# A change to a kernel

A Trainium2 kernel in Tile for eight cores. Each change is traced through the code before it is run; then its result is given, and at the end why.

## The reference

~~~python
import numpy as np
import jax
import jax.numpy as jnp
def _softmax(x, axis=-1):
    return jax.nn.softmax(x, axis=axis)
def _gelu(x):
    return jax.nn.gelu(x, approximate=True)
def _silu(x):
    return jax.nn.silu(x)
def _sigmoid(x):
    return jax.nn.sigmoid(x)
def _layernorm(x, axis=-1, eps=1e-5):
    m = jnp.mean(x, axis=axis, keepdims=True)
    v = jnp.var(x, axis=axis, keepdims=True)
    return (x - m) / jnp.sqrt(v + eps)
def _scatter_add(tgt, idx, src, axis=0):
    return tgt.at[idx].add(src)
def _segment_sum(src, seg, n):
    return jax.ops.segment_sum(src, seg, n)
kernel_name = 'mk_conv_seq_d2_conv_nchw256_8c8d96'
def setup_float32(seed: int = 0):
    np.random.seed(seed)
    _w = jnp.asarray
    def _rec_inputs():
        import jax
        import jax.numpy as jnp
        _gk = jax.random.key(0)
        x = -0.0002928 + 1 * jax.random.normal(jax.random.fold_in(_gk, 1), (4, 256, 64, 64), jnp.float32)
        return x
    x = _rec_inputs()
    def _L0_conv_setup():
        import jax, jax.numpy as jnp
        import numpy as np
        from jax import lax
        B, C, H, W = (4, 256, 64, 64)
        DN = ('NCHW', 'OIHW', 'NCHW')
        key = jax.random.key(0)
        k1, k2, k3, k4, k5 = jax.random.split(key, 5)
        x = jax.random.normal(k1, (B, C, H, W), dtype=jnp.float32)
        w1 = jax.random.normal(k2, (128, C, 7, 7), dtype=jnp.float32) * 0.02
        b1 = jax.random.normal(k3, (128,), dtype=jnp.float32) * 0.02
        w2 = jax.random.normal(k4, (49, 128, 1, 1), dtype=jnp.float32) * 0.02
        b2 = jax.random.normal(k5, (49,), dtype=jnp.float32) * 0.02
        return {'x': x, 'w1': w1, 'b1': b1, 'w2': w2, 'b2': b2}
    _L0_conv_all = _L0_conv_setup()
    _L0_conv_in = {k: v for k, v in _L0_conv_all.items() if k in ('w1', 'b1', 'w2', 'b2', )}
    del _L0_conv_all
    def _L1_conv_setup():
        import jax, jax.numpy as jnp
        import numpy as np
        EPS = 1e-05
        def _conv(x, w, stride=1, pad=0):
            return jax.lax.conv_general_dilated(x, w, window_strides=(stride, stride), padding=[(pad, pad), (pad, pad)], dimension_numbers=('NCHW', 'OIHW', 'NCHW'))
        def _bn_train(x, gamma, beta):
            mean = x.mean(axis=(0, 2, 3), keepdims=True)
            var = x.var(axis=(0, 2, 3), keepdims=True)
            xn = (x - mean) * jax.lax.rsqrt(var + EPS)
            return gamma[None, :, None, None] * xn + beta[None, :, None, None]
        key = jax.random.key(0)
        ks = jax.random.split(key, 4)
        N, Cin, H, W = (32, 256, 56, 56)
        mid = 64
        return {'x': jax.random.normal(ks[0], (N, Cin, H, W), jnp.float32), 'w1': jax.random.normal(ks[1], (mid, Cin, 1, 1), jnp.float32), 'g1': jnp.ones((mid,), jnp.float32), 'b1': jnp.zeros((mid,), jnp.float32), 'w2': jax.random.normal(ks[2], (mid, mid, 3, 3), jnp.float32), 'g2': jnp.ones((mid,), jnp.float32), 'b2': jnp.zeros((mid,), jnp.float32), 'w3': jax.random.normal(ks[3], (4 * mid, mid, 1, 1), jnp.float32), 'g3': jnp.ones((4 * mid,), jnp.float32), 'b3': jnp.zeros((4 * mid,), jnp.float32)}
    _L1_conv_all = _L1_conv_setup()
    _L1_conv_in = {k: v for k, v in _L1_conv_all.items() if k in ('w1', 'g1', 'b1', 'w2', 'g2', 'b2', 'w3', 'g3', 'b3', )}
    del _L1_conv_all
    return {
        "x": x,
        "L0_conv_w1": _L0_conv_in["w1"],
        "L0_conv_b1": _L0_conv_in["b1"],
        "L0_conv_w2": _L0_conv_in["w2"],
        "L0_conv_b2": _L0_conv_in["b2"],
        "L1_conv_w1": _L1_conv_in["w1"],
        "L1_conv_g1": _L1_conv_in["g1"],
        "L1_conv_b1": _L1_conv_in["b1"],
        "L1_conv_w2": _L1_conv_in["w2"],
        "L1_conv_g2": _L1_conv_in["g2"],
        "L1_conv_b2": _L1_conv_in["b2"],
        "L1_conv_w3": _L1_conv_in["w3"],
        "L1_conv_g3": _L1_conv_in["g3"],
        "L1_conv_b3": _L1_conv_in["b3"],
    }
def reference_float32(x, L0_conv_w1, L0_conv_b1, L0_conv_w2, L0_conv_b2, L1_conv_w1, L1_conv_g1, L1_conv_b1, L1_conv_w2, L1_conv_g2, L1_conv_b2, L1_conv_w3, L1_conv_g3, L1_conv_b3):
    import jax
    import jax.numpy as jnp
    def _L0_conv_ref(x, w1, b1, w2, b2):
        import jax, jax.numpy as jnp
        import numpy as np
        from jax import lax
        B, C, H, W = (4, 256, 64, 64)
        DN = ('NCHW', 'OIHW', 'NCHW')
        k = lax.conv_general_dilated(x, w1, window_strides=(1, 1), padding=[(6, 6), (6, 6)], rhs_dilation=(2, 2), dimension_numbers=DN) + b1[None, :, None, None]
        k = lax.conv_general_dilated(k, w2, window_strides=(1, 1), padding=[(0, 0), (0, 0)], dimension_numbers=DN) + b2[None, :, None, None]
        attn = jax.nn.softmax(k, axis=1)
        xp = jnp.pad(x, ((0, 0), (0, 0), (6, 6), (6, 6)))
        shifts = jnp.stack([xp[:, :, 2 * u:2 * u + x.shape[2], 2 * v:2 * v + x.shape[3]] for u in range(7) for v in range(7)], axis=1)
        return jnp.einsum('bkchw,bkhw->bchw', shifts, attn)
    def _L1_conv_ref(x, w1, g1, b1, w2, g2, b2, w3, g3, b3):
        import jax, jax.numpy as jnp
        import numpy as np
        EPS = 1e-05
        def _conv(x, w, stride=1, pad=0):
            return jax.lax.conv_general_dilated(x, w, window_strides=(stride, stride), padding=[(pad, pad), (pad, pad)], dimension_numbers=('NCHW', 'OIHW', 'NCHW'))
        def _bn_train(x, gamma, beta):
            mean = x.mean(axis=(0, 2, 3), keepdims=True)
            var = x.var(axis=(0, 2, 3), keepdims=True)
            xn = (x - mean) * jax.lax.rsqrt(var + EPS)
            return gamma[None, :, None, None] * xn + beta[None, :, None, None]
        residual = x
        h = jax.nn.relu(_bn_train(_conv(x, w1, 1, 0), g1, b1))
        h = jax.nn.relu(_bn_train(_conv(h, w2, 1, 1), g2, b2))
        h = _bn_train(_conv(h, w3, 1, 0), g3, b3)
        return jax.nn.relu(h + residual)
    def _gn(v, G=32, eps=1e-5):
        B_, C_, H_, W_ = v.shape
        g = v.reshape(B_, G, C_ // G, H_, W_)
        m = jnp.mean(g, axis=(2, 3, 4), keepdims=True)
        s = jnp.var(g, axis=(2, 3, 4), keepdims=True)
        return ((g - m) / jnp.sqrt(s + eps)).reshape(v.shape)
    def _ln_c(v, eps=1e-6):
        m = jnp.mean(v, axis=1, keepdims=True)
        s = jnp.var(v, axis=1, keepdims=True)
        return (v - m) / jnp.sqrt(s + eps)
    def _ln_t(v, eps=1e-5):
        m = jnp.mean(v, axis=-1, keepdims=True)
        s = jnp.var(v, axis=-1, keepdims=True)
        return (v - m) / jnp.sqrt(s + eps)
    def _to_tokens(v):
        B_, C_, H_, W_ = v.shape
        return v.reshape(B_, C_, H_ * W_).transpose(0, 2, 1)
    def _from_tokens(t, like):
        B_, C_, H_, W_ = like.shape
        return t.transpose(0, 2, 1).reshape(B_, C_, H_, W_)
    x = _L0_conv_ref(x, L0_conv_w1, L0_conv_b1, L0_conv_w2, L0_conv_b2)
    x = _L1_conv_ref(x, L1_conv_w1, L1_conv_g1, L1_conv_b1, L1_conv_w2, L1_conv_g2, L1_conv_b2, L1_conv_w3, L1_conv_g3, L1_conv_b3)
    return x
_drawn_inputs = setup_float32
def setup_float32(seed=0):
    import zlib
    import numpy as np
    out = dict(_drawn_inputs(seed))
    spreads = {'L1_conv_g1': (1.0, 0.2),
     'L1_conv_b1': (0.0, 0.1),
     'L1_conv_g2': (1.0, 0.2),
     'L1_conv_b2': (0.0, 0.1),
     'L1_conv_g3': (1.0, 0.2),
     'L1_conv_b3': (0.0, 0.1)}
    factors = {'L0_conv_b1': 8.0}
    for name, (base, spread) in spreads.items():
        noise = np.random.default_rng([zlib.crc32(name.encode()), seed]).standard_normal(out[name].shape)
        drawn = base * np.exp(spread * noise) if base else spread * noise
        out[name] = jnp.asarray(drawn.astype(out[name].dtype))
    for name, factor in factors.items():
        out[name] = (out[name] * factor).astype(out[name].dtype)
    return out
def setup_inputs():
    return {k: jnp.asarray(v).astype(jnp.bfloat16) for k, v in setup_float32(0).items()}
def reference(**inputs):
    out = reference_float32(**{k: v.astype(jnp.float32) for k, v in inputs.items()})
    return jax.tree.map(lambda v: v.astype(jnp.bfloat16), out)
~~~

## The kernel

This version passes the check below. Parts that the changes do not touch are left out, as marked.

~~~python
from contextlib import ExitStack
import ml_dtypes
import numpy as np
from concourse import bass, mybir
from concourse.kernels.custom_comms.operand import get_peer_info
from concourse.libnrt import ArmIdentity
BF = mybir.dt.bfloat16
F32 = mybir.dt.float32
ALU = mybir.AluOpType
ACT = mybir.ActivationFunctionType
ET = mybir.EngineType
AX = mybir.AxisListType
EPS = 1e-5
PAIRS = [((1, 1), (1, 2)), ((2, 1), (2, 2)), ((1, 3), (2, 3)), ((3, 1), (3, 2)), ((3, 3),)]
NT = {1: 4, 2: 4, 3: 3}
BOTH, TOP, BOT = 0, 1, 2
PHASE = {
    (0, 0): [(0, BOTH), (1, BOTH)],
    (0, 1): [(0, BOT), (1, BOT), (2, BOTH)],
    (1, 0): [(1, BOTH), (3, BOTH)],
    (1, 1): [(1, BOT), (2, BOT), (3, BOT), (4, BOTH)],
}
def input_shard_spec():
    return {"x": (("core_a", "core_b"), None, None, None)}
def _consts():
    bf = ml_dtypes.bfloat16
# ... lines 27 to 45 left out
    f2 = np.tile(np.eye(64, dtype=np.float32), (2, 2))
# ... lines 47 to 50 left out
    for r in range(8):
        for m in range(2):
            n = 1 / 8 if m == 0 else 1 / 16384
            sel3[4 * r + 2 * m, 3 * m], sel3[4 * r + 2 * m, 3 * m + 1] = n, -n
            sel3[4 * r + 2 * m + 1, 3 * m + 2] = n
# ... lines 56 to 58 left out
    hm[1, :64, 1] = 0
    return cb, cf, zsel[:49].reshape(49, -1).astype(bf), hm
def kernel(tc, ins, outs):
    nc = tc.nc
    out = outs[0]
    es = ExitStack()
    cb_np, cf_np, z_np, hm_np = _consts()
    cb_d = nc.inline_tensor(cb_np, name="cbf")
    cf_d = nc.inline_tensor(cf_np, name="cf32")
    z_d = nc.inline_tensor(z_np, name="zsel")
    hm_d = nc.inline_tensor(hm_np, name="hmask")
    by_logical = {ArmIdentity(k, n=128).logical: ArmIdentity(k, n=128) for k in range(128)}
    pid = nc.partition_id()
    half = pid % 2
    pp = es.enter_context(tc.sbuf_pool(name="persist", bufs=1))
    R = [pp.tile([128, 8, 512], BF, name=f"recv{k}") for k in range(8)]
    ev = [pp.tile([16 if i < 2 else 32, 128], F32, name=f"every{i}") for i in range(3)]
    EH = [pp.tile([128, 64], F32, name=f"eh{i}") for i in range(2)]
    cc = es.enter_context(
        tc.collective(
            replica_groups=[list(range(8))],
            shared_outs=[t[:] for t in (*R, *ev, *EH)],
            sems=12,
        )
    )
    sem_st, sem_halo, sem_r = cc.sems[0:3], cc.sems[3], cc.sems[4:12]
    cb = pp.tile([128, 128 + 32 + 147], BF, name="cb")
    cf = pp.tile([128, 256 + 9], F32, name="cf")
    zs = pp.tile([49, 8, 15, 32], BF, name="zs")
    hmask = pp.tile([128, 2], F32, name="hmask_t")
    ident = cb[:, 0:128]
    mask = cb[:, 128:160].rearrange("p (a b) -> p a b", a=2)
    fold = cb[:, 160:307].rearrange("p (a b) -> p a b", a=3)
    identf, foldf, selp, sel3 = cf[:, 0:128], cf[:, 128:256], cf[:, 256:259], cf[:, 259:265]
    xT = pp.tile([128, 4, 6, 256], BF, name="xT")
    w2T = pp.tile([128, 64], BF, name="w2T")
    w2Tp = pp.tile([128, 128], BF, name="w2Tp")
    bcol = pp.tile([128, 1], F32, name="bcol")
    w1cT = pp.tile([128, 2, 64], BF, name="w1cT")
    w3T = pp.tile([128, 256], BF, name="w3T")
    w3d = pp.tile([128, 2, 2, 64], BF, name="w3d")
    dgG = pp.tile([128, 2, 128], BF, name="dgG")
    w3s = pp.tile([128, 2, 2, 128], BF, name="w3s")
    w3z = pp.tile([128, 2, 256], BF, name="w3z")
    WB = pp.tile([128, 2, 3, 128], BF, name="WB")
    gb = pp.tile([128, 8], F32, name="gb")
    wp = es.enter_context(tc.sbuf_pool(name="wpool", bufs=2))
    dp = es.enter_context(tc.sbuf_pool(name="dpool", bufs=1))
    ps = es.enter_context(tc.psum_pool(name="ps", bufs=1))
    psB = es.enter_context(tc.psum_pool(name="psB", bufs=3))
    def bank(name, dt=F32):
        return psB.tile([128, 512 if dt == F32 else 1024], dt, name=name, tag="b")
    acc = {}
    wz = pp.tile([128, 512], BF, name="wz")
    epst = pp.tile([128, 1], F32, name="epst")
    def warm(n):
        b = bank("warm")
        for _ in range(n):
            nc.tensor.matmul(b[:], wz[:, 0:128], wz[:], start=True, stop=True)
    early_cm = tc.sbuf_pool(name="early", bufs=1)
    ep = early_cm.__enter__()
    xr = ep.tile([128, 2, 44, 64], BF, name="xr")
    ras = [[dp.tile([128, 11, 2, 76], BF, name=f"ra{a}_{m}") for a in range(3)] for m in range(2)]
    xc = ep.tile([128, 4, 24, 32], BF, name="xc")
    ms = tc.manual_schedule(engines={ET.PE, ET.DVE, ET.Activation, ET.SP})
    ms.__enter__()
    for h in range(2):
        nc.vector.memset(xr[:, :, 38 * h : 38 * h + 6, :], 0.0)
    for t in ras[0] + ras[1]:
        nc.gpsimd.memset(t[:, :, :, 0:6], 0.0)
        nc.gpsimd.memset(t[:, :, :, 70:76], 0.0)
    for r in (0, 23):
        nc.gpsimd.memset(xc[:, :, r, :], 0.0)
    x = ins["x"]
    def load_x(m):
        nc.sync.dma_start(
            out=xr[:, m, bass.ds(6 - 6 * half, 38), :],
            in_=x[0, m * 128 : m * 128 + 128, bass.ds(half * 26, 38), :],
        )
    w1d = ins["L0_conv_w1"]
    w1t = [ep.tile([128, 128, 49], BF, name="w1raw", bufs=2) for _ in range(2)]
    def load_w1(m, c0, c1):
        nc.sync.dma_start(
            out=w1t[m][:, c0:c1].rearrange("o c t -> o (c t)"),
            in_=w1d[:, m * 128 + c0 : m * 128 + c1].rearrange("o c u v -> o (c u v)"),
        )
    w2raw = ep.tile([49, 128], BF, name="w2raw")
    b1c = ep.tile([128, 1], BF, name="b1c")
    b2c = ep.tile([128, 1], BF, name="b2c")
    nc.vector.memset(wz[:], 0.0)
    nc.vector.memset(epst[:], EPS)
    nc.vector.memset(w2T[:], 0.0)
    nc.vector.memset(w2Tp[:], 0.0)
# ... lines 152 to 158 left out
    load_w1(1, 0, 128)
    nc.sync.dma_start(out=b1c[:], in_=ins["L0_conv_b1"].rearrange("(o a) -> o a", a=1))
    nc.sync.dma_start(out=b2c[64:113, :], in_=ins["L0_conv_b2"].rearrange("(o a) -> o a", a=1))
    nc.sync.dma_start(out=zs[:].rearrange("p a b c -> p (a b c)"), in_=z_d[:, :])
    nc.sync.dma_start(out=cf[:], in_=cf_d[:, :])
    nc.sync.dma_start(out=hmask[:], in_=hm_d[bass.ds(half, 1), :, :].rearrange("a p c -> p (a c)"))
    w1c = ep.tile([64, 256], BF, name="w1c")
    nc.sync.dma_start(out=w1c[:], in_=ins["L1_conv_w1"].rearrange("o c a b -> o (c a b)"))
    w2c = ep.tile([64, 64, 9], BF, name="w2c")
    nc.sync.dma_start(
        out=w2c[:].rearrange("o i t -> o (i t)"), in_=ins["L1_conv_w2"].rearrange("o i a b -> o (i a b)")
    )
    w3c = ep.tile([128, 2, 64], BF, name="w3c")
    nc.sync.dma_start(out=w3c[:], in_=ins["L1_conv_w3"].rearrange("(m o) c a b -> o m (c a b)", m=2))
    gbr = ep.tile([128, 8], BF, name="gbr")
    for i, nm in enumerate(("g1", "b1", "g2", "b2")):
        for h in range(2):
            nc.sync.dma_start(
                out=gbr[h * 64 : h * 64 + 64, i : i + 1],
                in_=ins["L1_conv_" + nm].rearrange("(o a) -> o a", a=1),
            )
    for i, nm in enumerate(("g3", "b3")):
        nc.sync.dma_start(
            out=gbr[:, 4 + 2 * i : 6 + 2 * i], in_=ins["L1_conv_" + nm].rearrange("(m o) -> o m", m=2)
        )
    nc.gpsimd.memset(WB[:], 0.0)
    nc.gpsimd.memset(w3z[:], 0.0)
    dummy = ep.tile([128, 1], F32, name="dummy")
    nc.scalar.copy(dummy[:], epst[:])
    warm(9)
    pw = bank("pw2", BF)
    nc.tensor.transpose(pw[:, 0:49], w2raw[:, :], ident[0:49, 0:49])
    warm(12)
    nc.vector.tensor_copy(w2T[:, 0:49], pw[:, 0:49])
    nc.vector.tensor_copy(w2Tp[:, 64:113], pw[:, 0:49])
    def make_bias():
        pb = bank("pbias")
        nc.tensor.matmul(pb[:, 0:1], w2Tp[:], b1c[:], start=True, stop=True)
        nc.vector.tensor_tensor(bcol[:], pb[:, 0:1], b2c[:], ALU.add)
    W = {}
    G = {}
    def fuse(m, groups=range(7)):
        if groups[0] == 0:
            W[m] = wp.tile([128, 49, 64], BF, name="W")
            nc.gpsimd.memset(W[m][:, :, 49:64], 0.0)
        w = W[m]
        for t0 in (8 * g for g in groups):
            n = min(8, 49 - t0)
            if m == 0 and t0 >= 24:
                b = ps.tile([128, 512], F32, name="pfuse0", tag=f"acc{t0 // 8 - 2}")
            elif m == 1 and t0 % 16:
                b = ps.tile([128, 512], F32, name="pfuse1", tag=f"acc{3 + t0 // 16 % 2}")
            else:
                b = bank("pfuse")
            for t in range(n):
                nc.tensor.matmul(
                    b[:, t * 64 : t * 64 + 49], w1t[m][:, :, t0 + t], w2T[:, 0:49], start=True, stop=True
                )
            dst = w[:, t0 : t0 + n, 0:49]
            src = b[:, 0 : n * 64].rearrange("p (t k) -> p t k", k=64)[:, :, 0:49]
            if (t0 // 8) % 2:
                nc.vector.tensor_copy(dst, src)
            else:
                nc.scalar.copy(dst, src)
    def fuse_sums(m, part):
        w = W[m] if part == 0 else G[m][0]
        wv = w[:].rearrange("p (u v) k -> p u v k", u=7)
        if part == 0:
            g12 = wp.tile([128, 4, 3, 64], BF, name="G12")
            G[m] = (w, g12)
            for mu in range(4):
                nc.vector.tensor_tensor(g12[:, mu], wv[:, 2 * mu, 0:6:2], wv[:, 2 * mu, 1:6:2], ALU.add)
            W[m] = lambda a, b, mu, mv: (
                wv[:, 2 * mu, 2 * mv] if b == 1 else (wv[:, 2 * mu, 6] if mv == 3 else g12[:, mu, mv])
            )
            return
        g12 = G[m][1]
        wu2 = wp.tile([128, 3, 7, 64], BF, name="WU2")
        g32 = wp.tile([128, 3, 3, 64], BF, name="G32")
        g22 = wp.tile([128, 3, 3, 64], BF, name="G22")
        for mu in range(3):
            nc.vector.tensor_tensor(wu2[:, mu], wv[:, 2 * mu], wv[:, 2 * mu + 1], ALU.add)
        for mu in range(3):
            nc.vector.tensor_tensor(g22[:, mu], wu2[:, mu, 0:6:2], wu2[:, mu, 1:6:2], ALU.add)
        for mu in range(3):
            nc.vector.tensor_tensor(
                g32[:, mu], wv[:, 2 * mu + 1, 0:6:2], wv[:, 2 * mu + 1, 1:6:2], ALU.add
            )
        def g(a, b, mu, mv):
            if a == 2:
                if mu == 3:
                    return g(1, b, 3, mv)
                if b == 2:
                    return g22[:, mu, mv] if mv < 3 else wu2[:, mu, 6]
                return wu2[:, mu, 2 * mv + (b == 3)]
            u = 2 * mu + (a == 3)
            if b == 2:
                if mv == 3:
                    return wv[:, u, 6]
                return (g12 if a == 1 else g32)[:, mu, mv]
            return wv[:, u, 2 * mv + (b == 3)]
        W[m] = g
    D = {}
    def rows(m, a):
        xm = xr[:, m].rearrange("p (i f) w -> p i f w", f=4)
        t = ras[m][a - 1]
        if a == 1:
            nc.vector.tensor_tensor(t[:, :, :, 6:70], xm[:, :, 0:2, :], xm[:, :, 2:4, :], ALU.subtract)
        elif a == 2:
            nc.scalar.copy(t[:, :, :, 6:70], xm[:, :, 2:4, :])
        else:
            nc.vector.tensor_tensor(
                t[:, 0:10, :, 6:70], xm[:, 1:11, 0:2, :], xm[:, 0:10, 2:4, :], ALU.subtract
            )
    def cols(m, a, b):
        d = dp.tile([128, 11, 4, 19], BF, name=f"D{a}{b}" + (f"_{m}" if 3 in (a, b) else ""))
        n = 11 if a < 3 else 10
        src = ras[m][a - 1][:, 0:n].rearrange("p i h w -> p (i h) w").rearrange("p g (j f) -> p g f j", f=4)
        dst = d[:, 0:n].rearrange("p i (h w) j -> p (i h) w j", h=2)
        def tap(off, cnt=19):
            return src[:, :, off % 4 : off % 4 + 2, off // 4 : off // 4 + cnt]
        if b == 1:
            nc.vector.tensor_tensor(dst, tap(0), tap(2), ALU.subtract)
        else:
            nc.vector.tensor_tensor(dst[:, :, :, 0:18], tap(4, 18), tap(2, 18), ALU.subtract)
        D[m, a, b] = d
    def moving(m, a, b, mu, mv):
        if b != 2:
            return D[m, a, b][:, mu : mu + 8, :, mv : mv + 16]
        v = ras[m][a - 1][:].rearrange("p i h (j f) -> p (i h) f j", f=4)
        return v[:, 2 * mu : 2 * mu + 16, 2:4, mv : mv + 16]
    def compact(m):
        xm = xr[:, m].rearrange("p (r h) (w f) -> p r h f w", h=2, f=2)
        xcv = xc[:].rearrange("p (h f) r w -> p h f r w", h=2)
        for h in range(2):
            nc.gpsimd.tensor_copy(
                xcv[:, h, :, 1:23, :].rearrange("p f r w -> p r f w"), xm[:, :, h, :, :]
            )
    def make_xT(m, cs=range(4)):
        for c in cs:
# ... lines 299 to 307 left out
            if c % 2:
                nc.vector.tensor_copy(dst, src)
            else:
                nc.scalar.copy(dst, src)
    def accv(k, h, b):
        v = acc[k][h * 64 : h * 64 + 64, :]
        if b == 2:
            return v.rearrange("p (g f j) -> p g f j", f=2, j=16)
        return v.rearrange("p (i c j) -> p i c j", c=4, j=16)
    def conv(m, k, lo=0, hi=None):
        if k not in acc:
            acc[k] = ps.tile([128, 512], F32, name=f"acc{k}", tag=f"acc{k}")
        pr = PAIRS[k]
        if len(pr) == 2:
# ... lines 322 to 325 left out
            for i in range(max(len(s0), len(s1))):
                seq += s0[i : i + 1] + s1[i : i + 1]
        else:
            s = [(pr[0], mu, mv) for mu in range(3) for mv in range(3)]
            seq = [(i % 2, p, mu, mv) for i, (p, mu, mv) in enumerate(s)]
        last = {h: max(i for i, q in enumerate(seq) if q[0] == h) for h in range(2)}
        seen = set()
        for i, (h, (a, b), mu, mv) in enumerate(seq):
            if not lo <= i < (len(seq) if hi is None else hi):
                seen.add(h)
                continue
            nc.tensor.matmul(
                accv(k, h, b),
                W[m](a, b, mu, mv),
                moving(m, a, b, mu, mv),
                start=(m == 0 and h not in seen),
                stop=(m == 1 and i == last[h]),
            )
            seen.add(h)
    rows(0, 1)
    rows(0, 2)
# ... lines 347 to 351 left out
    conv(0, 0)
    ms.__exit__(None, None, None)
    pe_only = es.enter_context(ExitStack())
    pe_only.enter_context(tc.manual_schedule(engines={ET.PE}))
    conv(0, 1)
    rows(1, 1)
# ... lines 358 to 373 left out
    rows(1, 3)
    nc.vector.tensor_copy(gb[:], gbr[:])
    pw1 = bank("pw1c", BF)
    for m in range(2):
        nc.tensor.transpose(pw1[:, m * 64 : m * 64 + 64], w1c[:, m * 128 : m * 128 + 128], ident[0:64, 0:64])
    nc.scalar.copy(w1cT[:].rearrange("p m o -> p (m o)"), pw1[:, 0:128])
    w2d = ep.tile([64, 9, 2, 64], BF, name="w2d")
    for h in range(2):
        nc.gpsimd.tensor_copy(w2d[:, :, h, :], w2c[:].rearrange("o i t -> o t i"))
    pw2 = bank("pw2c", BF)
    for t in range(9):
        nc.tensor.transpose(
            pw2[:, t * 64 : t * 64 + 64], w2d[:, t].rearrange("o h i -> o (h i)"), ident[0:64, 0:64]
        )
    tv = pw2[:, 0:576].rearrange("p (y x o) -> p y x o", y=3, x=3)
    nc.vector.tensor_copy(WB[0:64, 0, :, 0:64], tv[0:64, 1])
    nc.vector.tensor_copy(WB[0:64, 0, :, 64:128], tv[0:64, 0])
    nc.vector.tensor_copy(WB[0:64, 1, :, 64:128], tv[0:64, 2])
    nc.vector.tensor_copy(WB[64:128, 0, :, 0:64], tv[64:128, 0])
    nc.vector.tensor_copy(WB[64:128, 1, :, 0:64], tv[64:128, 2])
    nc.vector.tensor_copy(WB[64:128, 1, :, 64:128], tv[64:128, 1])
    for h in range(2):
        nc.gpsimd.tensor_copy(w3d[:, :, h, :], w3c[:])
    pw3 = bank("pw3c", BF)
    for m in range(2):
        nc.tensor.transpose(
            pw3[:, m * 128 : m * 128 + 128], w3d[:, m].rearrange("o h c -> o (h c)"), ident
        )
    nc.scalar.copy(w3T[:], pw3[:, 0:256])
    for h in range(2):
        nc.gpsimd.tensor_copy(w3z[64 * h : 64 * h + 64, h, :], w3T[64 * h : 64 * h + 64, :])
    nc.gpsimd.memset(w3s[:], 0.0)
    for m in range(2):
        nc.gpsimd.tensor_scalar(dgG[:, m], ident, gb[:, 4 + m : 5 + m], None, ALU.mult)
    early_cm.__exit__(None, None, None)
    lp = es.enter_context(tc.sbuf_pool(name="late", bufs=1, reuse_waits="tile"))
    A = [lp.tile([128, 3, 2, 4, 4, 32], BF, name=f"A{f}") for f in range(2)]
    Y = lp.tile([128, 2, 32, 64], BF, name="Y")
    S = lp.tile([128, 17, 66], BF, name="S")
    nc.gpsimd.memset(S[:, :, 0:1], 0.0)
    nc.gpsimd.memset(S[:, :, 65:66], 0.0)
    P = {}
    def evacP(k):
        p = lp.tile([128, 512], BF, name=f"P{k}")
        if k == 1:
            nc.scalar.activation(p[:], acc[k][:], ACT.Identity, bias=bcol[:])
        else:
            nc.scalar.copy(p[:], acc[k][:])
        P[k] = p
    AT = {}
    SM = {}
    def phaseL(fh, fw):
        L = bank("L")
        lst = PHASE[fh, fw]
        for t in range(4):
            for i, (k, f) in enumerate(lst):
                nc.tensor.matmul(
                    L[:, t * 49 : t * 49 + 49],
                    P[k][:, t * 128 : t * 128 + 128],
                    fold[:, f],
                    start=(t == 0 and i == 0),
                    stop=(i == len(lst) - 1),
                    skip_group_check=True,
                )
        Lv = L[:, 0:196].rearrange("p (t k) -> p t k", t=4)
        mx = lp.tile([128, 4], F32, name="mx", bufs=2)
        nc.vector.tensor_reduce(mx[:], Lv, axis=AX.X, op=ALU.max, negate=True)
        e = lp.tile([128, 4, 49], F32, name="e", bufs=2)
        sm = lp.tile([128, 4], F32, name="sm", bufs=2)
        for t in range(4):
            nc.scalar.activation(
                e[:, t], Lv[:, t], ACT.Exp, bias=mx[:, t : t + 1], accum_out=sm[:, t : t + 1]
            )
        SM[fh, fw] = (e, sm)
    def phaseN(fh, fw):
        e, sm = SM[fh, fw]
        nc.vector.reciprocal(sm[:], sm[:])
        at = lp.tile([128, 4, 49], BF, name="at", bufs=2)
        nc.vector.tensor_tensor(at[:], e[:], sm[:].unsqueeze(2).to_broadcast([128, 4, 49]), ALU.mult)
        AT[fh, fw] = at
    def phaseT(fh, fw):
        at = AT[fh, fw]
        pt = bank("pat", BF)
        for t in range(4):
            nc.tensor.transpose(pt[0:49, t * 128 : t * 128 + 128], at[:, t, :], ident)
        aT = lp.tile([49, 8, 4, 16], BF, name="aT", bufs=2)
        nc.scalar.copy(aT[:].rearrange("p a b c -> p (a b c)"), pt[0:49, 0:512])
        AT[fh, fw] = aT
    def phaseG(fh, fw, bs=(1, 0, 2)):
        aT = AT[fh, fw]
        for b in bs:
            rhs_ok = [rh for rh in range(2) if (2 * rh + fh, b) not in ((0, 2), (3, 0))]
            G = bank("G")
            Gv = G[:].rearrange("p (r t c j s) -> p r t c j s", r=2, t=4, c=4, j=4)
            av = aT[:].rearrange("p (t r) c (j s) -> p r t c s j", r=2, s=4)
            for rh in rhs_ok:
                r = 2 * rh + fh
                for s4 in range(4):
                    s = 2 * s4 + fw
                    ri = 4 * (b - 1) - r + 7
                    nc.tensor.matmul(
                        Gv[:, rh, :, :, :, s4],
                        zs[0:49, s, ri : ri + 4, :].rearrange("p a b -> p (a b)"),
                        av[:, rh, :, :, s4, :],
                        start=True,
                        stop=True,
                        skip_group_check=True,
                    )
            r0, r1 = rhs_ok[0], rhs_ok[-1] + 1
            n = (r1 - r0) * 16
            nc.vector.tensor_tensor(
                A[fh][:, b, r0:r1].rearrange("p r t c (w f) -> p f (r t c) w", f=2)[:, fw],
                G[:, r0 * 256 : r1 * 256].rearrange("p (g w) -> p g w", w=16),
                mask[:, fw].unsqueeze(1).to_broadcast([128, n, 16]),
                ALU.mult,
            )
    HX = ps.tile([128, 512], F32, name="HX", tag="acc0")
    HZ = ps.tile([128, 512], F32, name="HZ", tag="acc1")
    def conv1(dst, hp, row, i0, n, p0, first):
        for m in range(2):
            nc.tensor.matmul(
                dst[hp * 64 : hp * 64 + 64, p0 * 64 : (p0 + n) * 64],
                w1cT[:, m, :],
                Y[:, m].rearrange("p (i f) w -> p i f w", f=4)[:, i0 : i0 + n, row, :],
                start=(m == 0 and first),
                stop=(m == 1),
                skip_group_check=True,
            )
    def involute(fh, parts=((0, 0, 0), (1, 0, 1), (0, 1, 0), (1, 1, 1))):
        for m, tp, on_act in parts:
# ... lines 504 to 566 left out
    mt.enter_context(tc.manual_schedule(engines={ET.PE, ET.DVE, ET.Activation}))
# ... lines 568 to 598 left out
    pe_only.enter_context(tc.manual_schedule(engines={ET.PE}))
    def small(n, cols, name):
        return lp.tile([n, cols], F32, name=name)
    def stats_exchange(i, st, ncol, fold_m):
        pr = bank(f"prow{i}")
        nc.tensor.matmul(pr[0:ncol, 0:128], st[:, 0:ncol], fold_m, start=True, stop=True)
        row = small(ncol, 128, f"row{i}")
        nc.vector.tensor_copy(row[:], pr[0:ncol, 0:128])
        inc = cc.remote_dma_broadcast_einops(
            ev[i][:], row[:], remote_sem=sem_st[i], repeat="R s f -> S (R s) f"
        )
        return inc
    def bn_local(i, tiles):
        bs = lp.tile([128, len(tiles), 6], F32, name=f"bs{i}")
        for j, t in enumerate(tiles):
            nc.vector.bn_stats(bs[:, j], t)
        return bn_finish(i, bs)
    def bn_finish(i, bs):
        st = small(128, 2, f"st{i}")
        nc.vector.bn_aggr(st[:], bs[:].rearrange("p a b -> p (a b)"))
        nc.vector.scalar_tensor_tensor(st[:, 1:2], st[:, 0:1], st[:, 0:1], st[:, 1:2], ALU.mult, ALU.add)
        return st
    def bn_affine(i):
        pg = bank(f"pg{i}")
        nc.tensor.matmul(pg[:, 0:3], ev[i][:], selp[0:16, :], start=True, stop=True)
        v = small(128, 1, f"v{i}")
        sc = small(128, 1, f"sc{i}")
        bi = small(128, 1, f"bi{i}")
        nc.vector.tensor_scalar(v[:], pg[:, 1:2], pg[:, 0:1], pg[:, 2:3], ALU.mult, ALU.add)
        nc.scalar.activation(v[:], v[:], ACT.Abs_reciprocal_sqrt, bias=epst[:])
        nc.vector.tensor_tensor(sc[:], v[:], gb[:, 2 * i : 2 * i + 1], ALU.mult)
        nc.vector.tensor_scalar(bi[:], pg[:, 1:2], sc[:], gb[:, 2 * i + 1 : 2 * i + 2], ALU.mult, ALU.add)
        return sc, bi
# ... lines 632 to 635 left out
        info = get_peer_info(arm.pa, peer.pa)
# ... lines 637 to 652 left out
    warm(5)
    cc.wait_inc(sem_st[0], inc0, acquire=[ev[0][:]])
    cc.wait_inc(sem_halo, 32, acquire=[e[:] for e in EH])
    sc, bi = bn_affine(0)
    warm(4)
    xv = HX[:].rearrange("p (i w) -> p i w", i=8)
    zv = HZ[:].rearrange("p (i w) -> p i w", i=8)
    def aff(dst, src, on):
        nc.vector.tensor_scalar(dst, src, sc[on], bi[on], ALU.mult, ALU.add)
        nc.vector.tensor_scalar(dst, dst, 0.0, None, ALU.max)
# ... lines 663 to 674 left out
    for n, (j0, nj) in enumerate(((0, 8), (8, 4), (12, 4))):
        c2 = ps.tile([128, 512], F32, name=f"C2_{n}", tag=f"acc{2 + n}")
        for i in range(6):
            bl, dx = i // 3, i % 3
            nc.tensor.matmul(
                c2[:, 0 : nj * 64],
                WB[:, bl, dx, :],
# ... lines 682 to 685 left out
        C2.append(c2[:, 0 : nj * 64])
    warm(4)
    bs1 = lp.tile([128, 4, 6], F32, name="bs1")
    for j, t in enumerate((C2[0][:, 0:256], C2[0][:, 256:512], C2[1], C2[2])):
        nc.vector.bn_stats(bs1[:, j], t)
    st = small(128, 2, "st1")
    nc.vector.bn_aggr(st[:], bs1[:].rearrange("p a b -> p (a b)"))
    nc.vector.scalar_tensor_tensor(st[:, 1:2], st[:, 0:1], st[:, 0:1], st[:, 1:2], ALU.mult, ALU.add)
    inc1 = stats_exchange(1, st, 2, foldf)
    warm(5)
    cc.wait_inc(sem_st[1], inc1, acquire=[ev[1][:]])
    sc, bi = bn_affine(1)
    warm(6)
    H2 = []
    hs = small(128, 4, "hs")
    for q in range(4):
        h2 = lp.tile([128, 256], BF, name=f"H2_{q}")
        src = C2[0][:, 256 * q : 256 * q + 256] if q < 2 else C2[q - 1]
        if q >= 2:
            tmp = lp.tile([128, 256], F32, name="h2tmp", bufs=2)
            nc.vector.tensor_scalar(tmp[:], src, sc[:], bi[:], ALU.mult, ALU.add)
            nc.vector.tensor_scalar(h2[:], tmp[:], 0.0, 0.0, ALU.max, ALU.add, accum_out=hs[:, q : q + 1])
        else:
            nc.scalar.activation(h2[:], src, ACT.Relu, bias=bi[:], scale=sc[:], accum_out=hs[:, q : q + 1])
        H2.append(h2)
    cnt = [0]
    slots = [("acc0", ps), ("acc1", ps), ("b", psB), ("b", psB), ("b", psB), ("acc2", ps), ("acc3", ps), ("acc4", ps)]
    def conv3(m, q, tag=None):
        tg, pool = slots[cnt[0] % 8]
        cnt[0] += 1
        t = pool.tile([128, 512], F32, name="c3", tag=tg)
        for par in range(2):
            nc.tensor.matmul(
                t[:].rearrange("p (j r w) -> p r j w", r=2, w=64)[:, par],
                w3z[:, par, m * 128 : m * 128 + 128],
                H2[q][:],
                start=(par == 0),
                stop=True,
                skip_group_check=True,
            )
        return t
    bs3 = lp.tile([128, 4, 6], F32, name="bs3")
    sq3 = small(128, 4, "sq3")
    st3 = small(128, 4, "st3")
    hst = small(128, 1, "hst")
    hsb = lp.tile([128, 2], BF, name="hsb")
    nc.vector.tensor_reduce(hst[:], hs[:], axis=AX.X, op=ALU.add)
    nc.vector.tensor_copy(hsb[:, 0:1], hst[:])
    nc.vector.tensor_tensor(hsb[:, 1:2], hst[:], hsb[:, 0:1], ALU.subtract)
    for n, q in enumerate((0, 2, 1, 3)):
# ... lines 736 to 738 left out
        junk = lp.tile([128, 512], BF, name="junk", bufs=2)
        nc.scalar.activation(junk[:], t[:], ACT.Square, accum_out=sq3[:, q : q + 1])
    pm = bank("pm")
    for i in range(2):
        nc.tensor.matmul(pm[:, 0:1], w3T[:, 128:256], hsb[:, i : i + 1], start=(i == 0), stop=(i == 1))
    warm(2)
    nc.vector.tensor_copy(st3[:, 2:3], pm[:, 0:1])
    nc.vector.bn_aggr(st3[:, 0:2], bs3[:].rearrange("p a b -> p (a b)"))
    nc.vector.scalar_tensor_tensor(
        st3[:, 1:2], st3[:, 0:1], st3[:, 0:1], st3[:, 1:2], ALU.mult, ALU.add
    )
    nc.vector.tensor_reduce(st3[:, 3:4], sq3[:], axis=AX.X, op=ALU.add)
    FT = {}
    def preload(k):
        m, q = k // 4, k % 4
        FT[k] = (
            ps.tile([128, 512], F32, name=f"FT{k}", tag=f"acc{k}")
            if k < 5
            else psB.tile([128, 512], F32, name=f"FT{k}", tag="b")
        )
        nc.tensor.matmul(
            FT[k][:],
            ident,
            Y[:, m, 8 * q : 8 * q + 8, :].rearrange("p h w -> p (h w)"),
            start=True,
            stop=False,
            skip_group_check=True,
        )
    preload(0)
    preload(1)
    inc2 = stats_exchange(2, st3, 4, identf)
    for k in range(2, 5):
        preload(k)
    warm(5)
    cc.wait_inc(sem_st[2], inc2, acquire=[ev[2][:]])
    pg = bank("pg3")
    nc.tensor.matmul(pg[:, 0:6], ev[2][:], sel3[0:32, :], start=True, stop=True)
    sc3 = small(128, 2, "sc3")
    bi3 = small(128, 2, "bi3")
    v3 = small(128, 2, "v3")
    dg = lp.tile([128, 2, 128], BF, name="dg")
    pw3s = bank("pw3s")
    for m in range(2):
        c = slice(m, m + 1)
        g = [pg[:, 3 * m + i : 3 * m + i + 1] for i in range(3)]
        nc.vector.tensor_scalar(v3[:, c], g[1], g[0], g[2], ALU.mult, ALU.add)
        nc.scalar.activation(v3[:, c], v3[:, c], ACT.Abs_reciprocal_sqrt, bias=epst[:])
        nc.vector.tensor_scalar(dg[:, m], dgG[:, m], v3[:, c], None, ALU.mult)
        nc.tensor.matmul(
            pw3s[:, m * 128 : m * 128 + 128],
            w3d[:, m].rearrange("o h c -> o (h c)"),
            dg[:, m],
            start=True,
            stop=True,
            skip_group_check=True,
        )
    for m in range(2):
        c = slice(m, m + 1)
        for h in range(2):
            nc.vector.tensor_copy(
                w3s[64 * h : 64 * h + 64, m, h], pw3s[64 * h : 64 * h + 64, m * 128 : m * 128 + 128]
            )
        nc.vector.tensor_tensor(sc3[:, c], v3[:, c], gb[:, 4 + m : 5 + m], ALU.mult)
        nc.vector.tensor_scalar(
            bi3[:, c], pg[:, 3 * m + 1 : 3 * m + 2], sc3[:, c], gb[:, 6 + m : 7 + m], ALU.mult, ALU.add
        )
    F = [lp.tile([128, 512], BF, name=f"F{k}") for k in range(8)]
    for k in range(8):
        m, q = k // 4, k % 4
        if k > 4:
            preload(k)
        for par in range(2):
            nc.tensor.matmul(
                FT[k][:].rearrange("p (j r w) -> p r j w", r=2, w=64)[:, par],
                w3s[:, m, par],
                H2[q][:],
                start=False,
                stop=True,
                skip_group_check=True,
            )
        if k % 2:
            nc.vector.tensor_scalar(F[k][:], FT[k][:], bi3[:, m : m + 1], 0.0, ALU.add, ALU.max)
        else:
            nc.scalar.activation(F[k][:], FT[k][:], ACT.Relu, bias=bi3[:, m : m + 1])
    def dst(r, k):
        m, q = k // 4, k % 4
        h = 32 * (r % 2) + 8 * q
        return out[r // 2, 128 * m : 128 * m + 128, h : h + 8, :].rearrange("c h w -> c (h w)")
    for arm in tc.SwitchCoreId([ET.Pool, ET.SP, ET.Activation], n=128):
        r = arm.logical % 8
        if r == 0:
            for k in range(5):
                nc.sync.dma_start(out=dst(0, k), in_=F[k][:])
            for k in range(5, 8):
                nc.scalar.dma_start(out=dst(0, k), in_=F[k][:])
            n = sum(
                bin(get_peer_info(by_logical[arm.logical + i].pa, arm.pa).peer_dma_mask).count("1")
                for i in range(1, 8)
            )
            for k in range(8):
                cc.wait_inc(sem_r[k], n, acquire=[R[k][:]])
                for i in range(1, 8):
                    eng = nc.sync if k == 0 or (7 * k + i) % 2 else nc.scalar
                    eng.dma_start(out=dst(i, k), in_=R[k][:, i, :])
        else:
            peer = by_logical[arm.logical - r]
            info = get_peer_info(arm.pa, peer.pa)
            for k in range(8):
                cc.remote_dma(
                    R[k][:, r, :],
                    F[k][:],
                    remote_sem=sem_r[k],
                    pid=info.peer_pid,
                    routing_id=info.peer_routing_id,
                    dma_engine_mask=info.peer_dma_mask,
                )
    es.close()
~~~

## The check

Each version is built for the chip and then run in the instruction-level simulator with its race detector on. The run must end, and the outputs must be finite and agree with the reference within bounds. A version can fail by a data race, a semaphore race, a deadlock, NaN or inf, wrong values, a read of memory that it has not written, or a refusal by the build. The simulator fills memory that was never written with NaN and refuses most reads of bytes that still belong to an earlier tile. Tile gives a tile its slot at its first write; tiles of one tag take their slots in the order in which the code first writes them, while other ready work may be reordered; a deadlock over slots is found when the kernel is built.

## Change 1, to the kernel above

~~~diff
--- before.py
+++ after.py
@@ -71,17 +71,17 @@
     pid = nc.partition_id()
     half = pid % 2
     pp = es.enter_context(tc.sbuf_pool(name="persist", bufs=1))
-    R = [pp.tile([128, 8, 512], BF, name=f"recv{k}") for k in range(8)]
+    R = [pp.tile([128, 8, 512 * n], BF, name=f"recv{k}") for k, n in enumerate((1, 1, 2, 4))]
     ev = [pp.tile([16 if i < 2 else 32, 128], F32, name=f"every{i}") for i in range(3)]
     EH = [pp.tile([128, 64], F32, name=f"eh{i}") for i in range(2)]
     cc = es.enter_context(
         tc.collective(
             replica_groups=[list(range(8))],
             shared_outs=[t[:] for t in (*R, *ev, *EH)],
-            sems=12,
+            sems=8,
         )
     )
-    sem_st, sem_halo, sem_r = cc.sems[0:3], cc.sems[3], cc.sems[4:12]
+    sem_st, sem_halo, sem_r = cc.sems[0:3], cc.sems[3], cc.sems[4:8]
     cb = pp.tile([128, 128 + 32 + 147], BF, name="cb")
     cf = pp.tile([128, 256 + 9], F32, name="cf")
     zs = pp.tile([49, 8, 15, 32], BF, name="zs")
@@ -96,9 +96,8 @@
     bcol = pp.tile([128, 1], F32, name="bcol")
     w1cT = pp.tile([128, 2, 64], BF, name="w1cT")
     w3T = pp.tile([128, 256], BF, name="w3T")
-    w3d = pp.tile([128, 2, 2, 64], BF, name="w3d")
     dgG = pp.tile([128, 2, 128], BF, name="dgG")
-    w3s = pp.tile([128, 2, 2, 128], BF, name="w3s")
+    w3dz = pp.tile([128, 2, 2, 128], BF, name="w3dz")
     w3z = pp.tile([128, 2, 256], BF, name="w3z")
     WB = pp.tile([128, 2, 3, 128], BF, name="WB")
     gb = pp.tile([128, 8], F32, name="gb")
@@ -393,6 +392,9 @@
     nc.vector.tensor_copy(WB[64:128, 1, :, 0:64], tv[64:128, 2])
     nc.vector.tensor_copy(WB[64:128, 1, :, 64:128], tv[64:128, 1])
     for h in range(2):
+        nc.gpsimd.tensor_copy(w3dz[:, :, h, 64 * h : 64 * h + 64], w3c[:])
+    w3d = ep.tile([128, 2, 2, 64], BF, name="w3d")
+    for h in range(2):
         nc.gpsimd.tensor_copy(w3d[:, :, h, :], w3c[:])
     pw3 = bank("pw3c", BF)
     for m in range(2):
@@ -402,7 +404,7 @@
     nc.scalar.copy(w3T[:], pw3[:, 0:256])
     for h in range(2):
         nc.gpsimd.tensor_copy(w3z[64 * h : 64 * h + 64, h, :], w3T[64 * h : 64 * h + 64, :])
-    nc.gpsimd.memset(w3s[:], 0.0)
+    nc.gpsimd.memset(w3dz[:], 0.0)
     for m in range(2):
         nc.gpsimd.tensor_scalar(dgG[:, m], ident, gb[:, 4 + m : 5 + m], None, ALU.mult)
     early_cm.__exit__(None, None, None)
@@ -764,7 +766,21 @@
             stop=False,
             skip_group_check=True,
         )
-    preload(0)
+    pe_only.close()
+    fs = es.enter_context(ExitStack())
+    fs.enter_context(tc.manual_schedule(engines={ET.PE, ET.DVE, ET.Activation}))
+    def c3mm(k, lhs, start):
+        for par in range(2):
+            nc.tensor.matmul(
+                FT[k][:].rearrange("p (j r w) -> p r j w", r=2, w=64)[:, par],
+                lhs[:, par],
+                H2[k % 4][:],
+                start=(start and par == 0),
+                stop=True,
+                skip_group_check=True,
+            )
+    FT[0] = ps.tile([128, 512], F32, name="FT0", tag="acc0")
+    c3mm(0, w3z[:, :, 0:128], True)
     preload(1)
     inc2 = stats_exchange(2, st3, 4, identf)
     for k in range(2, 5):
@@ -773,83 +789,105 @@
     cc.wait_inc(sem_st[2], inc2, acquire=[ev[2][:]])
     pg = bank("pg3")
     nc.tensor.matmul(pg[:, 0:6], ev[2][:], sel3[0:32, :], start=True, stop=True)
+    warm(4)
     sc3 = small(128, 2, "sc3")
     bi3 = small(128, 2, "bi3")
     v3 = small(128, 2, "v3")
     dg = lp.tile([128, 2, 128], BF, name="dg")
+    w3s = [lp.tile([128, 2, 128], BF, name=f"w3s{m}") for m in range(2)]
+    F = [lp.tile([128, 512], BF, name=f"F{k}") for k in range(8)]
     pw3s = bank("pw3s")
-    for m in range(2):
+    def w3scale(m):
+        nc.scalar.activation(dg[:, m], dgG[:, m], ACT.Identity, scale=v3[:, m : m + 1])
+        for par in range(2):
+            nc.tensor.matmul(
+                pw3s[:, par * 128 : par * 128 + 128],
+                w3dz[:, m, par],
+                dg[:, m],
+                start=True,
+                stop=True,
+                skip_group_check=True,
+            )
+        nc.scalar.copy(w3s[m][:].rearrange("p a b -> p (a b)"), pw3s[:, 0:256])
+    def make_sc(m):
         c = slice(m, m + 1)
-        g = [pg[:, 3 * m + i : 3 * m + i + 1] for i in range(3)]
-        nc.vector.tensor_scalar(v3[:, c], g[1], g[0], g[2], ALU.mult, ALU.add)
-        nc.scalar.activation(v3[:, c], v3[:, c], ACT.Abs_reciprocal_sqrt, bias=epst[:])
-        nc.vector.tensor_scalar(dg[:, m], dgG[:, m], v3[:, c], None, ALU.mult)
-        nc.tensor.matmul(
-            pw3s[:, m * 128 : m * 128 + 128],
-            w3d[:, m].rearrange("o h c -> o (h c)"),
-            dg[:, m],
-            start=True,
-            stop=True,
-            skip_group_check=True,
-        )
-    for m in range(2):
+        nc.vector.tensor_tensor(sc3[:, c], v3[:, c], gb[:, 4 + m : 5 + m], ALU.mult)
+    def make_bi(m):
         c = slice(m, m + 1)
-        for h in range(2):
-            nc.vector.tensor_copy(
-                w3s[64 * h : 64 * h + 64, m, h], pw3s[64 * h : 64 * h + 64, m * 128 : m * 128 + 128]
-            )
-        nc.vector.tensor_tensor(sc3[:, c], v3[:, c], gb[:, 4 + m : 5 + m], ALU.mult)
         nc.vector.tensor_scalar(
             bi3[:, c], pg[:, 3 * m + 1 : 3 * m + 2], sc3[:, c], gb[:, 6 + m : 7 + m], ALU.mult, ALU.add
         )
-    F = [lp.tile([128, 512], BF, name=f"F{k}") for k in range(8)]
-    for k in range(8):
-        m, q = k // 4, k % 4
-        if k > 4:
-            preload(k)
-        for par in range(2):
-            nc.tensor.matmul(
-                FT[k][:].rearrange("p (j r w) -> p r j w", r=2, w=64)[:, par],
-                w3s[:, m, par],
-                H2[q][:],
-                start=False,
-                stop=True,
-                skip_group_check=True,
-            )
-        if k % 2:
+    def relu(k, on_act):
+        m = k // 4
+        if on_act:
+            nc.scalar.activation(F[k][:], FT[k][:], ACT.Relu, bias=bi3[:, m : m + 1])
+        else:
             nc.vector.tensor_scalar(F[k][:], FT[k][:], bi3[:, m : m + 1], 0.0, ALU.add, ALU.max)
-        else:
-            nc.scalar.activation(F[k][:], FT[k][:], ACT.Relu, bias=bi3[:, m : m + 1])
-    def dst(r, k):
+    for m in range(2):
+        g = [pg[:, 3 * m + i : 3 * m + i + 1] for i in range(3)]
+        nc.vector.tensor_scalar(v3[:, m : m + 1], g[1], g[0], g[2], ALU.mult, ALU.add)
+    nc.scalar.activation(v3[:, 0:1], v3[:, 0:1], ACT.Abs_reciprocal_sqrt, bias=epst[:])
+    make_sc(0)
+    ftmp = lp.tile([128, 512], F32, name="ftmp")
+    nc.vector.scalar_tensor_tensor(
+        ftmp[:], FT[0][:], sc3[:, 0:1], Y[:, 0, 0:8, :].rearrange("p h w -> p (h w)"), ALU.mult, ALU.add
+    )
+    w3scale(0)
+    nc.scalar.activation(v3[:, 1:2], v3[:, 1:2], ACT.Abs_reciprocal_sqrt, bias=epst[:])
+    make_bi(0)
+    make_sc(1)
+    make_bi(1)
+    preload(5)
+    nc.scalar.activation(F[0][:], ftmp[:], ACT.Relu, bias=bi3[:, 0:1])
+    c3mm(1, w3s[0], False)
+    c3mm(2, w3s[0], False)
+    c3mm(3, w3s[0], False)
+    relu(1, False)
+    w3scale(1)
+    relu(2, True)
+    preload(6)
+    c3mm(4, w3s[1], False)
+    relu(3, False)
+    c3mm(5, w3s[1], False)
+    relu(4, True)
+    preload(7)
+    c3mm(6, w3s[1], False)
+    relu(5, False)
+    c3mm(7, w3s[1], False)
+    relu(6, True)
+    relu(7, False)
+    fs.close()
+    GRP = [(0, 1), (1, 1), (2, 2), (4, 4)]
+    def dst(r, k, n):
         m, q = k // 4, k % 4
         h = 32 * (r % 2) + 8 * q
-        return out[r // 2, 128 * m : 128 * m + 128, h : h + 8, :].rearrange("c h w -> c (h w)")
+        return out[r // 2, 128 * m : 128 * m + 128, h : h + 8 * n, :].rearrange("c h w -> c (h w)")
     for arm in tc.SwitchCoreId([ET.Pool, ET.SP, ET.Activation], n=128):
         r = arm.logical % 8
         if r == 0:
-            for k in range(5):
-                nc.sync.dma_start(out=dst(0, k), in_=F[k][:])
-            for k in range(5, 8):
-                nc.scalar.dma_start(out=dst(0, k), in_=F[k][:])
+            for k in range(8):
+                eng = nc.sync if k < 5 else nc.scalar
+                eng.dma_start(out=dst(0, k, 1), in_=F[k][:])
             n = sum(
                 bin(get_peer_info(by_logical[arm.logical + i].pa, arm.pa).peer_dma_mask).count("1")
                 for i in range(1, 8)
             )
-            for k in range(8):
-                cc.wait_inc(sem_r[k], n, acquire=[R[k][:]])
+            for g, (k, nk) in enumerate(GRP):
+                cc.wait_inc(sem_r[g], n * nk, acquire=[R[g][:]])
                 for i in range(1, 8):
-                    eng = nc.sync if k == 0 or (7 * k + i) % 2 else nc.scalar
-                    eng.dma_start(out=dst(i, k), in_=R[k][:, i, :])
+                    eng = nc.scalar if k == 1 and i % 2 == 0 else nc.sync
+                    eng.dma_start(out=dst(i, k, nk), in_=R[g][:, i, :])
         else:
             peer = by_logical[arm.logical - r]
             info = get_peer_info(arm.pa, peer.pa)
-            for k in range(8):
-                cc.remote_dma(
-                    R[k][:, r, :],
-                    F[k][:],
-                    remote_sem=sem_r[k],
-                    pid=info.peer_pid,
-                    routing_id=info.peer_routing_id,
-                    dma_engine_mask=info.peer_dma_mask,
-                )
+            for g, (k0, nk) in enumerate(GRP):
+                for k in range(k0, k0 + nk):
+                    cc.remote_dma(
+                        R[g][:, r, 512 * (k - k0) : 512 * (k - k0) + 512],
+                        F[k][:],
+                        remote_sem=sem_r[g],
+                        pid=info.peer_pid,
+                        routing_id=info.peer_routing_id,
+                        dma_engine_mask=info.peer_dma_mask,
+                    )
     es.close()
~~~

### Trace

1. Hunks in order.
 - `R` goes from eight tiles of [128, 8, 512] to four of widths 512, 512, 1024 and 2048. `sems` goes from 12 to 8, and `sem_r` becomes `cc.sems[4:8]`.
 - Persistent `w3d` and `w3s` go. Persistent `w3dz` [128, 2, 2, 128] comes.
 - `w3c` is copied into `w3dz`, and `w3d` becomes a tile of `ep`.
 - `memset(w3s)` becomes `memset(w3dz)` at its old place.
 - `preload(0)` becomes a raw conv3 into `FT[0]` (tag acc0). PE, DVE and Activation go into a manual schedule. `c3mm` is new.
 - The tail is rewritten: `w3s[m]`, `w3scale`, `ftmp`, `relu`, and the preloads 5 to 7 (tag b).
 - The output is grouped as (0,1), (1,1), (2,2), (4,4), with waits of `n * nk`.

2. Receive tiles and semaphores. Bytes per partition before: 8 × 8 × 512 × 2 = 65536. After: 8 × (512 + 512 + 1024 + 2048) × 2 = 65536. The semaphores are 3 + 1 + 4 = 8, so slices 0:3, 3 and 4:8 use all of them once.

3. Grouped sends. Group 0 sends k=0 into columns 0:512. Group 2 sends k=2 to 0:512 and k=3 to 512:1024. Group 3 sends k=4..7, the last to 1536:2048, which is the end of `R[3]`. Is any wait satisfiable by only part of the increments? Each k brought `n` in the passing code on its own semaphore; now nk of them share one, and the only wait is for the full `n * nk`. The total is reached only when all have landed, so sharing does no harm here.

4. Output views. `dst(i, 2, 2)` has m=0, q=2, so h runs 16:32 of the half: 16 rows × 64 = 1024 columns, as wide as `R[2][:, i, :]`. `dst(i, 4, 4)` has m=1, q=0, 32 rows = 2048 columns. `dst(0, k, 1)` is 512 wide. All shapes agree.

5. Who writes `w3dz`, and in what order? The lines, in trace order:
 - `nc.gpsimd.tensor_copy(w3dz[:, :, h, 64 * h : 64 * h + 64], w3c[:])` for h=0, then h=1. These fill columns 0:64 of the par-0 block and 64:128 of the par-1 block, for both m.
 - then the `w3d` copies, the pw3 transposes, `nc.scalar.copy(w3T[:], ...)` and the `w3z` copies.
 - then `nc.gpsimd.memset(w3dz[:], 0.0)`, over the whole tile.

 No later printed line writes `w3dz`. Its only reader is `w3dz[:, m, par]` in `w3scale`. Could the memset be scheduled ahead of the copies, since Pool is not under manual order? They overlap in bytes, so the write-after-write dependency from trace order keeps the memset after both copies. The weights are therefore erased, on every schedule.

6. Could an omitted line refill `w3dz`? The omitted parts near the use are 504-566, 568-598, 632-635, 637-652, 663-674, 682-685 and 736-738. The diff adds the name `w3dz` only in the lines printed there and leaves the omitted text as it was, so none of them can name it.

7. Consequence, by hand. `w3scale(0)`: `dg[:, 0]` is finite; the two matmuls give `pw3s[:, 0:256] = 0ᵀ · dg = 0`; `w3s[0]` becomes 0. `w3scale(1)` likewise gives `w3s[1] = 0`.
 - k=1: `preload(1)` leaves Y in FT[1]; `c3mm(1, w3s[0], False)` adds 0; `relu(1)` gives relu(Y + bi3).
 - k=4 and k=7: the same with `w3s[1]`.
 - k=0 does not use `w3s`: FT[0] is the raw product with `w3z`, scaled by `sc3` in `ftmp`, plus Y. It keeps its convolution term.

 So seven of the eight blocks on each core lose the normalised conv3 term. That term has per-channel spread near |g3|, which is around 1, so the loss is of the order of the output itself. The values are finite.

8. Does something stop the run before the outputs are compared? Reads of unwritten bytes first: the memset covers all of `w3dz`. `v3`, `sc3`, `bi3`, `dg` and `w3s[m]` are each written earlier in the tail than read. `ftmp` is written by `scalar_tensor_tensor` before the Relu of F[0].

9. Operands. `scalar_tensor_tensor(ftmp[:], FT[0][:], sc3[:, 0:1], Y...)` has one PSUM tensor input; the Trainium skill's PSUM page allows VectorE at most one. The `w3dz` copies and memset on Pool touch SBUF only. `c3mm` matmuls write 256 strided fp32 columns of one bank.

10. Accumulation bits. `c3mm(0, ..., True)`: par 0 starts and clears the bank's bits; par 1 addresses other columns, whose bits are clear, so it overwrites. For k≥1 the preload starts and writes all 512 columns, and both pars add. That matches the has_written rule on the PSUM page.

11. Slots of tag b (three): prow2, warm(5), pg, warm(4), pw3s, FT5, FT6, FT7. The latest release FT5 could need is pg's, whose last reader is `make_bi(1)`. On DVE that waits for `v3[:, 1:2]` on Activation, which waits for `w3scale(0)`'s matmuls, earlier on PE than `preload(5)`. FT6 and FT7 take what warm(4) and pw3s free; pw3s ends with the copy to `w3s[1]`, which needs PE work ahead of `preload(7)`. No cycle.

12. Engine orders. Activation: v3[0], dg0, copy w3s[0], v3[1], F[0], dg1, copy w3s[1], relu 2, 4, 6. DVE: v3 twice, sc3[0], ftmp, bi3[0], sc3[1], bi3[1], relu 1, 3, 5, 7. PE: each `c3mm` precedes its relu. `w3scale(1)` rewriting `pw3s[:, 0:256]` waits for the copy to `w3s[0]`, already ahead on Activation. Every edge points backward in trace order.

13. Space. Persistent bytes fall by 512 (`w3d`); `ep` grows by 512; the late pool gains 1024 for `w3s` and 2048 for `ftmp`. The total cannot be formed from the printed lines, and the growth is small. `w3d` in `ep` has its last reader in the pw3 transposes, before `early_cm.__exit__`.

14. Weighing. The certain fault is step 5: the zeroing of `w3dz` is traced after its fill. It yields finite results without the third convolution in blocks 1 to 7. Steps 8 to 12 show no earlier stop; a space refusal is only a small possibility. The forecast is that the run ends and the comparison with the reference finds wrong values.

Verdict before the run: it gives wrong values (chance of passing: 3 in 100).

### Result

The version gave wrong values.

~~~text
AssertionError: relative error 9.420705e-01 > 2e-2
assert 0.9420705293132451 < 0.02
~~~

## Trying a fix

Step 5 found this fault, and the error 0.942 against 2e-2 fits step 7: blocks 1 to 7 lose the conv3 term. The renamed memset of `w3dz` follows its fill. A repair can zero the tile before the two copies, since the off-diagonal halves still need zeros.

~~~diff
--- before.py
+++ after.py
@@ -392,4 +392,5 @@
     nc.vector.tensor_copy(WB[64:128, 1, :, 0:64], tv[64:128, 2])
     nc.vector.tensor_copy(WB[64:128, 1, :, 64:128], tv[64:128, 1])
+    nc.gpsimd.memset(w3dz[:], 0.0)
     for h in range(2):
         nc.gpsimd.tensor_copy(w3dz[:, :, h, 64 * h : 64 * h + 64], w3c[:])
@@ -405,5 +406,4 @@
     for h in range(2):
         nc.gpsimd.tensor_copy(w3z[64 * h : 64 * h + 64, h, :], w3T[64 * h : 64 * h + 64, :])
-    nc.gpsimd.memset(w3dz[:], 0.0)
     for m in range(2):
         nc.gpsimd.tensor_scalar(dgG[:, m], ident, gb[:, 4 + m : 5 + m], None, ALU.mult)
~~~

With the memset first, overlapping bytes keep both copies behind it, so block par holds the weights in columns 64 * par to 64 * par + 63 and zeros elsewhere. `w3scale` then gives the scaled weights of one row parity in `w3s[m][:, par]`. No tile, slot or semaphore count changes, and the failing run already got through the build. What remains is a value fault that the zeros hid, such as rounding or a wrong layout; the shapes agree, so that risk is small. Chance of passing: 94 in 100.

The patched version passed the check.

The run confirms that zeroing `w3dz` ahead of its fill brings the outputs within the bound; the patched version was not run on a chip. The patch cures the fault and gives up no part of the change. Its two hunks ran only together. The printed lines show no other place to mend: the memsets of `WB` and `w3z` already stand before their fills.

## Why change 1 failed

The rule that decides the case is Tile's. Overlapping writes to one tile keep the order in which the code writes them, because Tile tracks write-after-write dependencies. The memset kept the place of the old `memset(w3s[:], 0.0)`. There it was harmless, because `w3s` was filled only much later, from `pw3s`. A chip would be harmed too, since the erasure is ordered program behaviour and not an objection of the checker.

The trace in hindsight. The forecast was right. Step 5 decided it, by placing the memset after both copies on overlapping bytes; steps 6 and 7 carried it to seven of eight blocks.

Step 11 lists the first writes of tag b in the right order. Which freed bank each of FT5, FT6 and FT7 takes is not settled by the printed code. At the latest they need the releases of pg, warm(4) and pw3s, the tiles three places before them, and each of these comes from work ahead of the preload in question. The finding of no cycle stands.

The pass of the patched version settles step 13's open space total and the tail's orders for the simulator.

To carry over. When a tile is replaced by one filled at a different time, check that a clearing memset inherited from the old tile still comes before the new tile's fill in code order.
